# A change to a kernel

A Trainium2 kernel in raw Bass. Each change is traced through the code before it is run; then its result is given, and at the end why.

## The inputs

The reference program's inputs, by name, type and shape:

~~~text
x: float32 [4, 512, 512]
ctx_1024: float32 [4, 512, 256]
g_xattn: float32 [1]
g_ffn: float32 [1]
L0_xattn_in_proj_w: float32 [512, 256]
L0_xattn_conv_w: float32 [512, 4]
L0_xattn_conv_b: float32 [512]
L0_xattn_x_proj_w: float32 [48, 512]
L0_xattn_dt_proj_w: float32 [512, 16]
L0_xattn_dt_proj_b: float32 [512]
L0_xattn_A_log: float32 [512, 16]
L0_xattn_D: float32 [512]
L0_ffn_w_ln1: float32 [512]
L0_ffn_wq: float32 [512, 512]
L0_ffn_bq: float32 [512]
L0_ffn_wk: float32 [512, 512]
L0_ffn_bk: float32 [512]
L0_ffn_wv: float32 [512, 512]
L0_ffn_bv: float32 [512]
L0_ffn_wo: float32 [512, 512]
L0_ffn_w_ln2: float32 [512]
L0_ffn_w_router: float32 [512, 8]
L0_ffn_w_gate_e: float32 [8, 512, 352]
L0_ffn_w_up_e: float32 [8, 512, 352]
L0_ffn_w_down_e: float32 [8, 352, 512]
L0_ffn_w_sh_gate: float32 [512, 1408]
L0_ffn_w_sh_up: float32 [512, 1408]
L0_ffn_w_sh_down: float32 [1408, 512]
L0_ffn_w_sh_eg: float32 [512, 1]
~~~

## The kernel

This version passes the check below. Parts that the changes do not touch are left out, as marked.

~~~python
import numpy as np
from contextlib import ExitStack
import concourse.bass as bass
from concourse import mybir
B, L, H = 4, 512, 512
DC = 256
DI, NS, DR = 512, 16, 16
TAPS = 4
NH, HD = 16, 32
NE, EI, SI = 8, 352, 1408
NU = 12
P = 128
T4 = L // P
KC = H // P
# ... lines 15 to 18 left out
TT = 2 * P
NT = 2 * B * L // TT + NE - 1
NX = B * T4
GW = KC * 2 * EW
DW = NCH * H
ROUTE = 10
# ... lines 25 to 30 stand in the diff
        e.wait_ge(what, n)
def build(nc, x_in, ctx_in, gates_in, w_in_in, chan_in, xproj_in, dtproj_in, watt_in, bqk_in,
# ... lines 33 to 36 left out
    ALU, ACT, AX = mybir.AluOpType, mybir.ActivationFunctionType, mybir.AxisListType
    SCALE = float(HD) ** -0.5
    ctx = ExitStack()
    with ctx:
# ... lines 41 to 47 left out
        ident = keep("ident", [P, P])
        identb = keep("identb", [P, P], bf16)
        mask = keep("mask", [P, P])
        maskb = keep("maskb", [P, P], bf16)
        chan = keep("chan", [P, T4, TAPS + 3 + NS])
        aneg = keep("aneg", [P, T4, NS])
# ... lines 54 to 79 left out
        mid = arena(sa)
        DL = mid("DL", [P, T4, L])
        DU = mid("DU", [P, T4, L])
        ZS = mid("ZS", [P, T4, L])
        YA = mid("YA", [P, T4, L])
# ... lines 85 to 89 left out
        cT = mid("cT", [P, DC // P, L])
        Ct = mid("Ct", [P, T4, NS])
# ... lines 92 to 94 left out
        GB = mid("GB", [P, T4, L])
        TS = GB
        sh = ExitStack()
        HS = arena(sh)("HS", [P, 2, T4, L])
# ... lines 99 to 110 stand in the diff
        wal = mid("wal", [P, KC, 4 * H], f32r)
        sq = ExitStack()
        wraw = arena(sq)("wraw", [P, 2, 4 * H])
        sq.close()
        QK = mid("QK", [P, 2 * T4, L])
        V = mid("V", [P, T4, H])
        bqk = mid("bqk", [P, 2 * T4])
        bvb = mid("bvb", [P, H])
        rope = mid("rope", [P, 2, L])
        perm = mid("perm", [P, P])
# ... lines 121 to 125 left out
        hp2 = mid("hp2", [P, H])
        cth = mid("cth", [P, KC, P], f32r)
# ... lines 128 to 134 stand in the diff
        s3 = ExitStack()
        moe = arena(s3)
# ... lines 137 to 144 left out
        hah0 = moe("hah0", [P, KC, L], f32r)
        hal0 = moe("hal0", [P, KC, L], f32r)
        ft = moe("ft", [P, 2, L])
# ... lines 148 to 181 left out
        s3.close()
        wgr, wdr = (wgr0, wgr1), (wdr0, wdr1)
# ... lines 184 to 192 stand in the diff
        ctx_in_s = sem("ctx_loaded")
        x_ld = [[sem(f"x_loaded{h}_{i}") for i in range(T4)] for h in range(2)]
# ... lines 195 to 203 left out
        dt_mm, dt_abs, dt_rel, dt_e, dt_l = [sem("delta_" + n) for n in ("product", "abs", "relu", "exp", "log")]
        dl_s, du_s = sem("delta_done"), sem("delta_times_u")
        yi_mm, yi_done, zT_ready = sem("du_term_product"), sem("y_started"), sem("z_transposed")
        dA_ready, gb_ready, scan_done = sem("decay_ready"), sem("input_ready"), sem("scan_done")
        hT_ready, y_acc, y_z, x1_done = sem("states_transposed"), sem("y_added"), sem("y_gated"), sem("x1_done")
# ... lines 209 to 213 left out
        v_mm, v_done = sem("v_product"), sem("v_ready")
        qk_mm, qb_ready, rot_mm, rope_c, rope_s, qk_done = [sem(n) for n in
                                                            ("qk_product", "qk_biased", "qk_rotated", "rope_cos", "rope_sin", "qk_ready")]
        s_mm, mx_done, ex_done = sem("scores_ready"), sem("row_max"), sem("exp_ready")
        ri_done, p_done = sem("row_sum_inverse"), sem("probs_normed")
        t_mm, pt_done, pv_mm = sem("probs_transposed"), sem("probs_copied"), sem("pv_ready")
        cth_done, ctl_done = sem("context_hi"), sem("context_lo")
        wo_mm, xl_done, xm_done, xacc_done, sq_done, r2_s, hp2_done = [
            sem(n) for n in ("wo_product", "residual_normed", "residual_done", "residual_summed", "square_sum", "rms2",
                             "h2_scaled")]
        h2_mm, hw_done, h2h_kept, h2l_kept, rt_mm, lg_done = [
# ... lines 225 to 269 left out
        def raw_of(job):
            if job < NSH:
                return 0, job
            i = job - NSH
# ... lines 274 to 282 stand in the diff
                at(sp, xp_mm, T4 * s)
                sp.dma_start(cT[:], ctx_in[s]).then_inc(ctx_in_s, 16)
            def load_x(s, i):
                at(sp, x2_st[i], 16 * (s - 1))
                sp.dma_start(xa[:, s % 2, i, :], x_in[s][:, i, :]).then_inc(x_ld[s % 2][i], 16)
            def load_b_row(s, n):
                at(sp, gb_ready, NB * s + T4 * (n - 1))
                sp.dma_start(BB[:, n % 2, :], b_scratch[s, n:n + 1, :].partition_broadcast(P)
                             ).then_inc(bb_in[n % 2], 16)
# ... lines 292 to 308 left out
            def load_weights(c):
                at(sp, wal_done, c - 1)
                sp.dma_start(wraw[:, c % 2, :], watt_in[:, c, :]).then_inc(wraw_in[c % 2], 16)
# ... lines 312 to 322 left out
            def rows_out(b, i, step):
                t = T4 * b + i
                if step == 0:
                    sp.wait_ge(xacc_done, t + 1)
                    sp.dma_start(x2d[b, :, i, :], xa[:, b % 2, i, :]).then_inc(x2_st[i], 16)
                if step == 1:
                    sp.wait_ge(hp2_done, t + 1)
                    sp.dma_start(h2d[t], hp2[:]).then_inc(h2_st, 16)
                if step == 2:
                    sp.wait_ge(h2l_kept, t + 1)
                    for j, part in enumerate((h2h, h2l)):
                        sp.dma_start(hhd[j, b, :, :, i * P:(i + 1) * P], part[:].bitcast(f32)).then_inc(hh_st, 16)
                    if b + 2 < B:
                        load_x(b + 2, i)
            def round_(b, s):
# ... lines 338 to 340 left out
                if s < B:
                    sp.wait_ge(xd_ready, s + 1)
                    sp.dma_start(b_scratch[s], xd[DR:DR + NS, :]).then_inc(b_stored, 16)
# ... lines 344 to 346 left out
                    for n in range(2):
                        load_b_row(s, n)
# ... lines 349 to 351 left out
                if s == B:
# ... lines 353 to 356 left out
                        load_down(0, c, NE)
                    sp.wait_ge(qk_done, 2 * T4 * B)
# ... lines 359 to 371 stand in the diff
            for step in range(3):
                rows_out(B - 1, T4 - 1, step)
# ... lines 374 to 428 left out
        def _(pe):
            def split_product(out_, parts, rhs_parts, n, wait=lambda k: None):
                for k in range(n):
                    wait(k)
                    for j, (a, b) in enumerate(((0, 0), (0, 1), (1, 0))):
                        mm = nc.tensor.matmul(out_, parts[a](k), rhs_parts[b](k),
                                              start=(k == 0 and j == 0), stop=(k == n - 1 and j == 2))
                return mm
            def inproj(s, et):
# ... lines 438 to 444 left out
                for k in range(DC // P):
                    mm = nc.tensor.matmul(HT[et % 2][:], w_in[:, k, et * P:(et + 1) * P], cT[:, k, :],
                                          start=(k == 0), stop=(k == DC // P - 1))
                mm.then_inc(xp_mm, 1)
            def xdbl(s):
                for et in range(T4):
# ... lines 451 to 453 left out
                    mm = nc.tensor.matmul(HT[0][0:N3, :], xproj[:, et, :], DU[:, et, :],
                                          start=(et == 0), stop=(et == T4 - 1))
                mm.then_inc(xd_mm, 1)
            def du_term(s, tt):
# ... lines 458 to 464 left out
                for et in range(T4):
                    mm = nc.tensor.matmul(HT[(tt + 1) % 2][:, et * P:(et + 1) * P],
                                          DU[:, et, tt * P:(tt + 1) * P], ddiag[:, et, :], start=True, stop=True)
                mm.then_inc(yi_mm, 1)
            def turn_c(s):
                pe.wait_ge(yi_done, T4 * s + 3)
                for tt in range(T4):
                    mm = nc.tensor.transpose(HT[1][:, tt * N3:(tt + 1) * N3], xd[:, tt * P:(tt + 1) * P],
                                             ident[0:N3, 0:N3])
                mm.then_inc(ct_mm, 1)
            def delta(s, et):
# ... lines 476 to 479 left out
                if et > 1:
                    pe.wait_ge(dt_rel, T4 * s + et - 1)
                nc.tensor.matmul(HT[et % 2][:], dtproj[:, et * P:(et + 1) * P], xd[0:DR, :],
                                 start=True, stop=True).then_inc(dt_mm, 1)
            def turn_states(s, q):
                n, tt = divmod(q, T4)
# ... lines 486 to 500 stand in the diff
                    mm = nc.tensor.transpose(HT[tt % 2][:, rt * P:(rt + 1) * P],
                                             ZS[:, rt, tt * P:(tt + 1) * P], ident[:])
                mm.then_inc(zT_ready, 1)
# ... lines 504 to 510 stand in the diff
                mm.then_inc(h1_mm, 1)
            def values(b, tt):
                pe.wait_ge(h1_hi, KC * b + KC)
                pe.wait_ge(h1_lo, KC * b + KC)
                split_product(A[tt][:], [lambda k, w=w: w[:, k, tt * P:(tt + 1) * P] for w in (h1h, h1l)],
                              [lambda k, w=w: w[:, k, 2 * H:3 * H] for w in (wah, wal)], KC).then_inc(v_mm, 1)
            def product(b, m):
                if m < 2:
# ... lines 519 to 565 stand in the diff
                    pe.wait_ge(xm_done, t + 1)
                    pe.wait_ge(hp2_done, t + 1)
                    for k in range(KC):
                        mm = nc.tensor.transpose(WK[:, k * P:(k + 1) * P], hp2[:, k * P:(k + 1) * P], ident[:])
                    mm.then_inc(h2_mm, 1)
                if step == 2:
                    pe.wait_ge(h2h_kept, t + 1)
                    pe.wait_ge(h2l_kept, t + 1)
                    split_product(WK[:, 0:ROUTE], [lambda k, w=w: w[:, k, :] for w in (h2h, h2l)],
                                  [lambda k, w=w: w[:, k, :] for w in (rth, rtl)], KC).then_inc(rt_mm, 1)
            def round_(b, s):
                att, scn = b >= 0, s < B
# ... lines 578 to 601 left out
                for m in range(8):
                    if att:
# ... lines 604 to 606 left out
                    if scn:
# ... lines 608 to 612 left out
                        if 2 <= m < 6:
                            delta(s, m - 2)
# ... lines 615 to 632 stand in the diff
                    for tt in range(T4):
# ... lines 634 to 642 left out
            for step in range(3):
                finish(B - 1, T4 - 1, step)
            def moe_stage():
# ... lines 646 to 651 left out
                def shared_gate_up(s):
# ... lines 653 to 657 left out
                    for up, bk in ((0, FG), (1, FU)):
                        o = up * EW + c * P
                        mm = split_product(bk[s % 2][:],
# ... lines 661 to 746 left out
        def _(act):
# ... lines 748 to 781 left out
            def z_rows(s, rt):
                act.wait_ge(z_norm, 4 * s + 4)
                nc.scalar.activation(ZS[:, rt, :], xa[:, s % 2, rt, :], ACT.Identity,
                                     bias=zst[:, 3, rt:rt + 1], scale=zst[:, 1, rt:rt + 1]).then_inc(z_n, 1)
            def z_tanh(s, rt):
# ... lines 787 to 791 left out
                nc.scalar.activation(TS[:, 2 + rt % 2, :], ZS[:, rt, :], ACT.Tanh, scale=0.5).then_inc(z_t, 1)
            def delta_abs(s, et):
# ... lines 794 to 798 left out
                nc.scalar.activation(TS[:, et, :], HT[et % 2][:], ACT.Abs,
                                     bias=chan[:, et, TAPS + 1:TAPS + 2]).then_inc(dt_abs, 1)
            def delta_exp(s):
                act.wait_ge(dt_abs, T4 * s + T4)
                nc.scalar.activation(TS[:], TS[:], ACT.Exp, scale=-1.0).then_inc(dt_e, 1)
            def delta_log(s, et):
                act.wait_ge(dt_e, s + 1)
# ... lines 806 to 825 stand in the diff
                                     bias=ast[:, b % 2, 9, tt:tt + 1], scale=ast[:, b % 2, 8, tt:tt + 1]
                                     ).then_inc(a_hp, 1)
            def h1_round(b, k):
                act.wait_ge(h1_mm, T4 * b + T4)
                nc.scalar.activation(h1h[:, k, :], A[k][:], ACT.Copy, scale=wln[:, 0, k:k + 1]).then_inc(h1_hi, 1)
            def bias(b, m):
                act.wait_ge(qk_mm, 8 * b + m + 1)
# ... lines 833 to 858 stand in the diff
                if step == 1:
                    act.wait_ge(xm_done, t + 1)
                    at(act, h2_st, 16 * t)
                    nc.scalar.activation(hp2[:], XL[:], ACT.Square, accum_out=ss[:, i:i + 1]).then_inc(sq_done, 1)
                if step == 2:
                    act.wait_ge(r2_s, 3 * t + 3)
                    nc.scalar.activation(hp2[:], XL[:], ACT.Copy, scale=r2[:, 1, i:i + 1]).then_inc(hp2_done, 1)
                if step == 3:
                    act.wait_ge(hw_done, t + 1)
                    at(act, hh_st, 32 * t)
                    nc.scalar.activation(h2h[:], hw, ACT.Copy).then_inc(h2h_kept, 1)
            def round_(b, s):
                att, scn = b >= 0, s < B
# ... lines 872 to 902 left out
                for m in range(8):
                    if att:
                        bias(b, m)
                    if scn:
# ... lines 907 to 915 left out
                if scn:
                    for et in range(T4):
# ... lines 918 to 941 stand in the diff
                    act.wait_ge(wg_in[raw][c], 16 * (n + 1))
                    if c == 0 and 0 < job <= NSH:
                        act.wait_ge(gu_mm, last_step(job - 1))
                    if c == 0 and job > NSH + 1:
                        act.wait_ge(gu_mm, SHARED + NCH * (job - NSH - 1))
                    nc.scalar.activation(wgh[raw][:, c, :], wgr[raw][:, c * 2 * EW:(c + 1) * 2 * EW], ACT.Copy
                                         ).then_inc(wgh_s, 1)
                return part
# ... lines 950 to 959 left out
            def moe_stage():
# ... lines 961 to 972 left out
                def tile_hi(i):
                    if i >= 2:
                        act.wait_ge(gu_mm, SHARED + NCH * (i - 1))
                    for k in range(KC):
                        act.wait_ge(t_tr, 2 * i + k // 2 + 1)
                        nc.scalar.activation(xth[:, i % 2, k, :], TB[k // 2][:, (k % 2) * TT:(k % 2 + 1) * TT], ACT.Copy,
                                             scale=wln[:, 1, k:k + 1]).then_inc(t_xh, 1)
# ... lines 980 to 1039 left out
        def _(dve):
# ... lines 1041 to 1068 left out
            def delta_relu(s, et):
                dve.wait_ge(dt_abs, T4 * s + et + 1)
                nc.vector.tensor_scalar(DL[:, et, :], HT[et % 2][:], chan[:, et, TAPS + 1:TAPS + 2], 0.0,
                                        ALU.add, ALU.max).then_inc(dt_rel, 1)
            def delta_sum(s, et):
                dve.wait_ge(dt_l, T4 * s + et + 1)
                dve.wait_ge(dt_rel, T4 * s + et + 1)
                nc.vector.tensor_tensor(DL[:, et, :], DL[:, et, :], TS[:, et, :], ALU.add).then_inc(dl_s, 1)
            def delta_u(s, et):
# ... lines 1078 to 1080 left out
                nc.vector.scalar_tensor_tensor(DU[:, et, :], DU[:, et, :], 0.5, DL[:, et, :],
                                               ALU.mult, ALU.mult).then_inc(du_s, 1)
            def scan(s, k):
                n, et = blocks(k)
                if k == 0 and s:
                    dve.wait_ge(qk_mm, 8 * s)
                    dve.wait_ge(v_mm, T4 * s)
                if et == 0 and n >= 2:
# ... lines 1089 to 1095 stand in the diff
                if q < T4:
                    dve.wait_ge(yi_done, T4 * s + T4)
# ... lines 1098 to 1104 stand in the diff
                    dve.wait_ge(y_acc, NB * s + NB - T4 + tt + 1)
                    dve.wait_ge(zT_ready, T4 * s + tt + 1)
                    nc.vector.tensor_tensor(YA[:, tt, :], HT[tt % 2][:], YA[:, tt, :], ALU.mult).then_inc(y_z, 1)
                for tt in range(T4):
                    dve.wait_ge(y_z, T4 * s + tt + 1)
                    row = xa[:, s % 2, tt, :]
                    nc.vector.scalar_tensor_tensor(row, YA[:, tt, :], tg[:, 2:3], row, ALU.mult, ALU.add
# ... lines 1112 to 1114 left out
            def h1_rest(b, k):
                dve.wait_ge(h1_hi, KC * b + k + 1)
                nc.vector.scalar_tensor_tensor(h1l[:, k, :], A[k][:], wln[:, 0, k:k + 1], h1h[:, k, :].bitcast(f32),
                                               ALU.mult, ALU.subtract).then_inc(h1_lo, 1)
            def values(b, tt):
                dve.wait_ge(v_mm, T4 * b + tt + 1)
                nc.vector.tensor_tensor(V[:, tt, :], A[tt][:], bvb[:], ALU.add).then_inc(v_done, 1)
            def rope_out(b, m):
                f = SCALE if m < T4 else 1.0
# ... lines 1124 to 1149 stand in the diff
                    nc.vector.tensor_tensor(XL[:], WK[:], XL[:], ALU.add).then_inc(xm_done, 1)
                    dve.wait_ge(xm_done, t + 1)
                    row = xa[:, b % 2, i, :]
                    nc.vector.scalar_tensor_tensor(row, XL[:], tg[:, 1:2], row, ALU.mult, ALU.add
                                                   ).then_inc(xacc_done, 1)
                if step == 2:
                    dve.wait_ge(h2_mm, t + 1)
                    dve.wait_ge(xacc_done, t + 1)
                    nc.vector.tensor_tensor(hw, WK[:].rearrange("p (k t) -> p k t", k=KC),
                                            wln[:, 1, :].unsqueeze(2).broadcast_to([P, KC, P]), ALU.mult
                                            ).then_inc(hw_done, 1)
                if step == 3:
                    dve.wait_ge(rt_mm, t + 1)
# ... lines 1163 to 1170 stand in the diff
                    conv(s, 0)
                if b > 0:
                    finish(b - 1, T4 - 1, 1)
                if scn:
                    conv(s, 1)
                if att:
                    for k in range(KC):
                        h1_rest(b, k)
                if scn:
# ... lines 1180 to 1193 left out
                if scn:
# ... lines 1195 to 1197 left out
                for m in range(8):
                    if att:
                        rope_out(b, m)
                    if scn and 2 <= m < 6:
                        delta_relu(s, m - 2)
                if scn:
                    for et in range(T4):
# ... lines 1205 to 1231 stand in the diff
                raw, _ = raw_of(job)
                for c in range(2):
                    dve.wait_ge(wgh_s, KC * job + c + 1)
                    nc.vector.tensor_tensor(wgl[raw][:, c, :], wgr[raw][:, c * 2 * EW:(c + 1) * 2 * EW],
                                            wgh[raw][:, c, :].bitcast(f32), ALU.subtract).then_inc(glv, 1)
            def low_down(job):
                raw, _ = raw_of(job)
                for c in range(2):
                    dve.wait_ge(wdh_s, NCH * job + c + 1)
                    nc.vector.tensor_tensor(wdl[raw][:, c, :], wdr[raw][:, c * H:(c + 1) * H],
                                            wdh[raw][:, c, :].bitcast(f32), ALU.subtract).then_inc(dlv, 1)
            def moe_stage():
# ... lines 1244 to 1372 left out
                for i in range(NT):
                    more = i + 1 < NT
# ... lines 1375 to 1397 left out
            for et in range(T4):
                nc.vector.tensor_scalar(ddiag[:, et, :], ident[:], chan[:, et, TAPS + 2:TAPS + 3], 0.5,
                                        ALU.mult, ALU.mult).then_inc(ddiag_s, 1)
            for r in range(-1, B):
                if r == 0:
                    dve.wait_ge(attc_in, 80)
                    dve.wait_ge(rt_split, 1)
                    nc.vector.tensor_tensor(rtl[:], rtw[:], rth[:].bitcast(f32), ALU.subtract).then_inc(rt_split, 1)
# ... lines 1406 to 1412 stand in the diff
        def _(pool):
            def z_norms(s):
                pool.wait_ge(z_mv, T4 * s + T4)
                at(pool, z_n, T4 * s)
# ... lines 1417 to 1423 left out
            def driven(s, k):
                n, et = blocks(k)
                if k == 0:
                    pool.wait_ge(dl_s, T4 * s + T4)
                    pool.wait_ge(z_done, T4 * s + T4)
                if n == 0:
                    pool.wait_ge(du_s, T4 * s + et + 1)
                if et == 0:
                    pool.wait_ge(bb_in[n % 2], 16 * (NS // 2 * s + n // 2 + 1))
                at(pool, scan_done, NB * s + k - 3)
                nc.gpsimd.tensor_tensor(GB[:, k % 4, :], DU[:, et, :], BB[:, n % 2, :], ALU.mult).then_inc(gb_ready, 1)
            def rest_weights(c):
                pool.wait_ge(wah_done, c + 1)
                nc.gpsimd.tensor_tensor(wal[:, c, :], wraw[:, c % 2, :], wah[:, c, :].bitcast(f32), ALU.subtract
                                        ).then_inc(wal_done, 1)
# ... lines 1439 to 1456 left out
            def rope_cos(b, m):
                pool.wait_ge(qb_ready, 8 * b + m + 1)
                if m >= 2:
# ... lines 1460 to 1469 stand in the diff
                    pool.wait_ge(sq_done, t + 1)
                    nc.gpsimd.tensor_tensor(r2[:, 2, i:i + 1], ss[:, i:i + 1], perh[:, 0:1], ALU.mult).then_inc(r2_s, 1)
                    pool.wait_ge(r2_s, 3 * t + 1)
                    nc.gpsimd.tensor_tensor(r2[:, 0, i:i + 1], r2[:, 2, i:i + 1], eps6[:, 0:1], ALU.add).then_inc(r2_s, 1)
                    pool.wait_ge(r2_s, 3 * t + 2)
                    nc.gpsimd.tensor_tensor(r2[:, 1, i:i + 1], r2[:, 0, i:i + 1], mhalf[:, 0:1], ALU.pow
                                            ).then_inc(r2_s, 1)
                if step == 1:
                    pool.wait_ge(h2h_kept, t + 1)
                    nc.gpsimd.tensor_tensor(h2l[:], hw, h2h[:].bitcast(f32), ALU.subtract).then_inc(h2l_kept, 1)
            def round_(b, s):
                att, scn = b >= 0, s < B
                if att:
                    norms(b)
                if b > 0:
                    finish(b - 1, T4 - 1, 0)
                    finish(b - 1, T4 - 1, 1)
                if scn:
                    z_norms(s)
                if att:
                    for m in range(8):
                        rope_cos(b, m)
                if scn:
# ... lines 1493 to 1511 stand in the diff
                def part(c):
                    pool.wait_ge(wgh_s, KC * job + c + 1)
                    nc.gpsimd.tensor_tensor(wgl[raw][:, c, :], wgr[raw][:, c * 2 * EW:(c + 1) * 2 * EW],
                                            wgh[raw][:, c, :].bitcast(f32), ALU.subtract).then_inc(glp, 1)
                return part
            def low_down(job):
# ... lines 1518 to 1520 left out
                nc.gpsimd.tensor_tensor(wdl[raw][:, c, :], wdr[raw][:, c * H:(c + 1) * H],
                                        wdh[raw][:, c, :].bitcast(f32), ALU.subtract).then_inc(dlp, 1)
            def moe_stage():
                attention_ended(pool)
                def shared_rest(s):
                    u, b, c = steps[s]
                    pool.wait_ge(f_ah, s + 1)
                    nc.gpsimd.tensor_tensor(fal[:, b % 2, c, :], fa[:, s % 2, :], fah[:, b % 2, c, :].bitcast(f32),
                                            ALU.subtract).then_inc(f_al, 1)
# ... lines 1530 to 1588 left out
    bqk = np.concatenate([a["L0_ffn_bq"].reshape(T4, P).T, a["L0_ffn_bk"].reshape(T4, P).T], axis=1)
# ... lines 1590 to 1608 left out
    rope = np.stack([np.tile(np.concatenate([cos, cos]), (P // HD, 1)),
                     np.tile(np.concatenate([-sin, sin]), (P // HD, 1))], axis=1)
    d = np.arange(P)
    perm = np.zeros((P, P), f)
# ... lines 1613 to 1643 left out
~~~

## The check

Each version is built for the chip and then run in the instruction-level simulator with its race detector on. The run must end, and the outputs must be finite and agree with the reference within bounds. A version can fail by a data race, a semaphore race, a deadlock, NaN or inf, wrong values, a read of memory that it has not written, or a refusal by the build. The simulator fills memory that was never written with NaN and refuses most reads of bytes that still belong to an earlier tile. The race detector takes semaphore waits and drains, with what follows from them, as order. Queue order serves between TensorE's matmuls and transposes, except in the row-tile case below; on another engine it does not order a compute instruction's write after an earlier compute instruction's read, whatever the distance. It also counts as data races, when nothing orders them, two engines on one PSUM bank and 32-partition quadrant, reads included; two matmuls from different row tiles of one tiling mode into one bank and quadrant; and two Pool instructions in which different Q7 cores both read or both write the same 16 partitions, the cores being counted from each operand's start partition. A wait on an engine's compute instruction covers its earlier compute instructions. Most reads of SBUF or PSUM bytes last written under another tensor's name are refused, padding included.

## Change 1, to the kernel above

~~~diff
--- before.py
+++ after.py
@@ -25,6 +25,8 @@
 NB = NS * T4
 N3 = DR + 2 * NS
 UN = T4 * NH
+HG = 4
+NQ = UN // HG
 MASKED = -3.0e38
 def at(e, what, n):
     if n > 0:
@@ -99,12 +101,10 @@
         sh.close()
         h1h = mid("h1h", [P, KC, L], f32r)
         h1l = mid("h1l", [P, KC, L], f32r)
-        DA = mid("DA", [P, 2, L])
-        RS = DA
         BB = mid("BB", [P, 2, L])
-        EX = mid("EX", [P, 2, L])
-        QB = EX
-        PT = mid("PT", [P, 2, L])
+        EX = mid("EX", [P, HG, L])
+        QB, RS = EX[:, 0:2], EX[:, 2:4]
+        PT = mid("PT", [P, HG, L])
         RC = hp1 = PT
         xa = mid("xa", [P, 2, T4, H])
         wah = mid("wah", [P, KC, 4 * H], f32r)
@@ -128,7 +128,7 @@
         ctl = mid("ctl", [P, KC, P], f32r)
         h2h = mid("h2h", [P, KC, P], f32r)
         h2l = mid("h2l", [P, KC, P], f32r)
-        nm, rs, ri = [mid(n, [P, 2]) for n in ("nm", "rs", "ri")]
+        nm, rs, ri = [mid(n, [P, HG]) for n in ("nm", "rs", "ri")]
         ss = mid("ss", [P, T4])
         r2 = mid("r2", [P, 3, T4])
         sa.close()
@@ -184,9 +184,11 @@
         wgh, wgl, wdh, wdl = (wgh0, wgh1), (wgl0, wgl1), (wdh0, wdh1), (wdl0, wdl1)
         bank = [pb(f"bank{k}", [P, L]) for k in range(8)]
         A = bank[0:4]
-        SB, PB = bank[0:2], bank[2:4]
-        CX, WK = bank[4], bank[5]
+        SB = bank[0:4]
+        CX = WK = bank[4]
+        PB = bank[5]
         HT = bank[6:8]
+        DA = bank[7]
         FG, FU, FD = bank[0:2], bank[2:4], bank[4:6]
         TB = bank[6:8]
         const_in, scanw_in, attc_in = sem("const_in"), sem("scan_weights_loaded"), sem("att_consts_loaded")
@@ -274,9 +276,8 @@
             return i % 2, i // 2 + (0 if i % 2 else NSH)
         def blocks(v):
             return divmod(v, T4)
-        def unit(v):
-            i, h = divmod(v, NH)
-            return i, h, h // 4, HD * (h % 4)
+        def quad(q):
+            return divmod(q, NH // HG)
         @block.sync
         def _(sp):
             def load_ctx(s):
@@ -359,13 +360,14 @@
                     sp.wait_ge(v_mm, T4 * B)
                     for j, part in enumerate((hah0, hal0)):
                         sp.dma_start(part[:].bitcast(f32), hhd[j, 0]).then_inc(hh_ld[0], 16)
-                for v in range(0, UN, 4):
-                    if s < B and v // 4 + 2 < NS:
-                        load_b_row(s, v // 4 + 2)
-                    if s == 0 and v in (16, 24):
-                        load_weights(v // 8)
-                    if b >= 0 and v >= NH and v % NH in (4, 8, 12):
-                        rows_out(b, v // NH - 1, v % NH // 4 - 1)
+                for q in range(NQ):
+                    if s < B and q + 2 < NS:
+                        load_b_row(s, q + 2)
+                    if s == 0 and q in (4, 6):
+                        load_weights(q // 2)
+                    i, m = quad(q)
+                    if b >= 0 and i and m:
+                        rows_out(b, i - 1, m - 1)
             begin()
             for r in range(-1, B):
                 round_(r, r + 1)
@@ -486,15 +488,15 @@
                 if tt == 0:
                     pe.wait_ge(scan_done, NB * s + T4 * n + T4)
                 if q:
-                    at(pe, y_acc, NB * s + q - 1)
+                    at(pe, y_acc, NB * s + q)
                 for et in range(T4):
-                    mm = nc.tensor.transpose(HT[tt % 2][:, et * P:(et + 1) * P],
+                    mm = nc.tensor.transpose(HT[0][:, et * P:(et + 1) * P],
                                              HS[:, n % 2, et, tt * P:(tt + 1) * P], ident[:])
                 mm.then_inc(hT_ready, 1)
             def turn_z(s, tt):
                 pe.wait_ge(z_done, T4 * s + T4)
                 if tt < 2:
-                    pe.wait_ge(y_acc, NB * s + NB - 1 + tt)
+                    pe.wait_ge(y_acc, NB * s + NB)
                 else:
                     pe.wait_ge(y_z, T4 * s + tt - 1)
                 for rt in range(T4):
@@ -504,7 +506,6 @@
             def turn_rows(b, tt):
                 if tt == 0:
                     at(pe, ex_done, UN * b)
-                    at(pe, pt_done, UN * b)
                 pe.wait_ge(a_hp, T4 * b + tt + 1)
                 for k in range(KC):
                     mm = nc.tensor.transpose(A[k][:, tt * P:(tt + 1) * P], hp1[:, tt % 2, k * P:(k + 1) * P], ident[:])
@@ -519,47 +520,53 @@
                     at(pe, lg_done, T4 * b)
                 else:
                     pe.wait_ge(qb_ready, 8 * b + m - 1)
-                split_product((CX, WK)[m % 2][:], [lambda k, w=w: w[:, k, m * P:(m + 1) * P] for w in (wah, wal)],
+                split_product((CX, PB)[m % 2][:], [lambda k, w=w: w[:, k, m * P:(m + 1) * P] for w in (wah, wal)],
                               [lambda k, w=w: w[:, k, :] for w in (h1h, h1l)], KC).then_inc(qk_mm, 1)
             def rotate(b, m):
                 pe.wait_ge(qb_ready, 8 * b + m + 1)
                 if m < 2:
-                    pe.wait_ge(v_done, T4 * b + m + 3)
+                    pe.wait_ge(v_done, T4 * b + m + 1)
                 else:
                     pe.wait_ge(rope_s, 8 * b + m - 1)
-                nc.tensor.matmul(PB[m % 2][:], perm[:], QB[:, m % 2, :], start=True, stop=True).then_inc(rot_mm, 1)
-            def scores(b, v):
-                i, h, m, r = unit(v)
+                nc.tensor.matmul(A[m % 2][:], perm[:], QB[:, m % 2, :], start=True, stop=True).then_inc(rot_mm, 1)
+            def scores(b, q):
+                i, m = quad(q)
                 W = P * (i + 1)
-                if v == 0:
+                if q == 0:
                     pe.wait_ge(v_done, T4 * b + T4)
                     pe.wait_ge(qk_done, 8 * b + 8)
-                at(pe, ex_done, UN * b + v - 1)
-                nc.tensor.matmul(SB[v % 2][:, 0:W], QK[r:r + HD, m, i * P:(i + 1) * P], QK[r:r + HD, 4 + m, 0:W],
-                                 start=True, stop=False)
-                nc.tensor.matmul(SB[v % 2][:, W - P:W], identb[:], maskb[:], start=False, stop=True).then_inc(s_mm, 1)
+                at(pe, ex_done, UN * b + HG * q)
+                for a in range(HG):
+                    r = HD * a
+                    nc.tensor.matmul(SB[a][:, 0:W], QK[r:r + HD, m, i * P:(i + 1) * P], QK[r:r + HD, 4 + m, 0:W],
+                                     start=True, stop=False)
+                for a in range(HG):
+                    nc.tensor.matmul(SB[a][:, W - P:W], identb[:], maskb[:], start=False, stop=True).then_inc(s_mm, 1)
             def turn(b, v):
-                i = v // NH
+                q, a = divmod(v, HG)
+                i, m = quad(q)
                 pe.wait_ge(p_done, UN * b + v + 1)
-                at(pe, pt_done, UN * b + v - 1)
+                at(pe, pt_done, UN * b + v)
                 for kb in range(i + 1):
-                    mm = nc.tensor.transpose(PB[v % 2][:, kb * P:(kb + 1) * P], EX[:, v % 2, kb * P:(kb + 1) * P],
-                                             ident[:])
+                    mm = nc.tensor.transpose(PB[:, kb * P:(kb + 1) * P], EX[:, a, kb * P:(kb + 1) * P], ident[:])
                 mm.then_inc(t_mm, 1)
-            def weigh(b, v):
-                i, h, m, r = unit(v)
-                pe.wait_ge(pt_done, UN * b + v + 1)
-                if h == 0:
-                    at(pe, ctl_done, T4 * b + i)
+            def weigh(b, q):
+                i, m = quad(q)
+                pe.wait_ge(pt_done, UN * b + HG * (q + 1))
+                at(pe, ctl_done, NQ * b + q)
+                if i and m < 3:
+                    pe.wait_ge((xm_done, hw_done, lg_done)[m], T4 * b + i)
                 for kb in range(i + 1):
-                    mm = nc.tensor.matmul(CX[r:r + HD, m * P:(m + 1) * P], V[:, kb, h * HD:(h + 1) * HD],
-                                          PT[:, v % 2, kb * P:(kb + 1) * P], start=(kb == 0), stop=(kb == i))
+                    for a in range(HG):
+                        h = HG * m + a
+                        mm = nc.tensor.matmul(CX[HD * a:HD * (a + 1), 0:P], V[:, kb, h * HD:(h + 1) * HD],
+                                              PT[:, a, kb * P:(kb + 1) * P], start=(kb == 0), stop=(kb == i))
                 mm.then_inc(pv_mm, 1)
             def finish(b, i, step):
                 t = T4 * b + i
+                pe.wait_ge(ctl_done, HG * (t + 1) + (step if i < T4 - 1 else 0))
                 if step == 0:
                     at(pe, lg_done, t)
-                    pe.wait_ge(ctl_done, t + 1)
                     split_product(WK[:], [lambda k, w=w: w[:, k, :] for w in (cth, ctl)],
                                   [lambda k, w=w: w[:, k, 3 * H:4 * H] for w in (wah, wal)], KC).then_inc(wo_mm, 1)
                 if step == 1:
@@ -615,18 +622,19 @@
                 if att:
                     rotate(b, 7)
                     scores(b, 0)
-                    scores(b, 1)
-                for v in range(UN):
+                for q in range(NQ):
+                    i, m = quad(q)
+                    if att and q + 1 < NQ:
+                        scores(b, q + 1)
+                    for a in range(HG):
+                        if att:
+                            turn(b, HG * q + a)
+                        if scn and q:
+                            turn_states(s, T4 * (q - 1) + a)
+                        if att and a == 1 and i and m < 3:
+                            finish(b, i - 1, m)
                     if att:
-                        turn(b, v)
-                        if v + 2 < UN:
-                            scores(b, v + 2)
-                    if scn and v >= T4:
-                        turn_states(s, v - T4)
-                    if att:
-                        weigh(b, v)
-                        if v >= NH and v % NH in (0, 6, 10):
-                            finish(b, v // NH - 1, (0, 6, 10).index(v % NH))
+                        weigh(b, q)
                 if scn:
                     for q in range(NB - T4, NB):
                         turn_states(s, q)
@@ -806,20 +814,19 @@
                 nc.scalar.activation(TS[:, et, :], TS[:, et, :], ACT.Ln, bias=1.0).then_inc(dt_l, 1)
             def decay(s, k):
                 n, et = blocks(k)
+                if k == 0:
+                    act.wait_ge(dt_rel, T4 * s + T4)
                 if n == 0:
                     act.wait_ge(dl_s, T4 * s + et + 1)
-                    if k < 2 and s:
-                        act.wait_ge(qk_done, 8 * s)
-                at(act, scan_done, NB * s + k - 1)
-                nc.scalar.activation(DA[:, k % 2, :], DL[:, et, :], ACT.Exp, scale=aneg[:, et, n:n + 1]
-                                     ).then_inc(dA_ready, 1)
+                at(act, scan_done, NB * s + k)
+                nc.scalar.activation(DA[:], DL[:, et, :], ACT.Exp, scale=aneg[:, et, n:n + 1]).then_inc(dA_ready, 1)
             def round_weights(c):
                 act.wait_ge(wraw_in[c % 2], 16 * (c // 2 + 1))
                 nc.scalar.activation(wah[:, c, :], wraw[:, c % 2, :], ACT.Copy).then_inc(wah_done, 1)
             def rows(b, tt):
                 if tt == 0:
                     act.wait_ge(a_norm, 10 * b + 10)
-                    at(act, pv_mm, UN * b)
+                    at(act, pv_mm, NQ * b)
                 if tt >= 2:
                     act.wait_ge(h1_mm, T4 * b + tt - 1)
                 nc.scalar.activation(hp1[:, tt % 2, :], xa[:, b % 2, tt, :], ACT.Identity,
@@ -833,26 +840,29 @@
                 if m >= 2:
                     act.wait_ge(rot_mm, 8 * b + m - 1)
                     act.wait_ge(rope_c, 8 * b + m - 1)
-                nc.scalar.activation(QB[:, m % 2, :], (CX, WK)[m % 2][:], ACT.Identity, bias=bqk[:, m:m + 1]
+                nc.scalar.activation(QB[:, m % 2, :], (CX, PB)[m % 2][:], ACT.Identity, bias=bqk[:, m:m + 1]
                                      ).then_inc(qb_ready, 1)
             def probs(b, v):
-                W = P * (v // NH + 1)
+                q, a = divmod(v, HG)
+                W = P * (quad(q)[0] + 1)
                 act.wait_ge(mx_done, UN * b + v + 1)
-                at(act, t_mm, UN * b + v - 1)
-                nc.scalar.activation(EX[:, v % 2, 0:W], SB[v % 2][:, 0:W], ACT.Exp, bias=nm[:, v % 2:v % 2 + 1],
-                                     accum_out=rs[:, v % 2:v % 2 + 1]).then_inc(ex_done, 1)
+                at(act, t_mm, UN * b + v - HG + 1)
+                nc.scalar.activation(EX[:, a, 0:W], SB[a][:, 0:W], ACT.Exp, bias=nm[:, a:a + 1],
+                                     accum_out=rs[:, a:a + 1]).then_inc(ex_done, 1)
             def keep_turned(b, v):
-                W = P * (v // NH + 1)
+                q, a = divmod(v, HG)
+                W = P * (quad(q)[0] + 1)
                 act.wait_ge(t_mm, UN * b + v + 1)
-                at(act, pv_mm, UN * b + v - 1)
-                nc.scalar.activation(PT[:, v % 2, 0:W], PB[v % 2][:, 0:W], ACT.Copy).then_inc(pt_done, 1)
+                at(act, pv_mm, NQ * b + q)
+                nc.scalar.activation(PT[:, a, 0:W], PB[:, 0:W], ACT.Copy).then_inc(pt_done, 1)
+            def context(b, q):
+                i, m = quad(q)
+                act.wait_ge(pv_mm, NQ * b + q + 1)
+                at(act, wo_mm, T4 * b + i)
+                nc.scalar.activation(cth[:, m, :], CX[:, 0:P], ACT.Copy).then_inc(cth_done, 1)
             def finish(b, i, step):
                 t = T4 * b + i
                 if step == 0:
-                    act.wait_ge(pv_mm, UN * b + NH * (i + 1))
-                    at(act, wo_mm, t)
-                    nc.scalar.activation(cth[:], CX[:].rearrange("p (k t) -> p k t", k=KC), ACT.Copy
-                                         ).then_inc(cth_done, 1)
                     at(act, h2l_kept, t)
                     nc.scalar.activation(XL[:], xa[:, b % 2, i, :], ACT.Identity, bias=ast[:, b % 2, 2, i:i + 1],
                                          scale=ast[:, b % 2, 1, i:i + 1]).then_inc(xl_done, 1)
@@ -918,24 +928,50 @@
                         delta_log(s, et)
                     decay(s, 0)
                 if att:
-                    probs(b, 0)
-                for v in range(UN):
-                    if att and v >= NH and v % NH == 0:
-                        finish(b, v // NH - 1, 0)
-                    if att and v + 1 < UN:
-                        probs(b, v + 1)
-                    if scn and v + 1 < NB:
-                        decay(s, v + 1)
+                    for a in range(HG):
+                        probs(b, a)
+                for q in range(NQ):
+                    i, m = quad(q)
+                    k, v, w = T4 * q, HG * q, HG * (q + 1)
+                    more = att and q + 1 < NQ
+                    if att and q:
+                        context(b, q - 1)
+                    if att and i and m < 3:
+                        finish(b, i - 1, (0, 2, 3)[m])
                     if att:
                         keep_turned(b, v)
-                        if v >= NH and v % NH in (3, 5, 9):
-                            finish(b, v // NH - 1, 1 + (3, 5, 9).index(v % NH))
-                    if s == 0 and v % 8 == 7 and v // 8 < KC:
-                        round_weights(v // 8)
-                    if s == B and 20 <= v < 20 + KC:
-                        split_gate_up(0)(v - 20)
-                    if s == B and v == 20 + KC:
+                    if scn:
+                        decay(s, k + 1)
+                    if more:
+                        probs(b, w)
+                    if att:
+                        keep_turned(b, v + 1)
+                    if more:
+                        probs(b, w + 1)
+                    if scn:
+                        decay(s, k + 2)
+                    if att:
+                        keep_turned(b, v + 2)
+                    if more:
+                        probs(b, w + 2)
+                    if att:
+                        keep_turned(b, v + 3)
+                    if more:
+                        probs(b, w + 3)
+                    if scn:
+                        decay(s, k + 3)
+                    if att and i and m == 0:
+                        finish(b, i - 1, 1)
+                    if scn and k + 4 < NB:
+                        decay(s, k + 4)
+                    if s == 0 and q % 2 and q // 2 < KC:
+                        round_weights(q // 2)
+                    if s == B and 5 <= q < 5 + KC:
+                        split_gate_up(0)(q - 5)
+                    if s == B and q == 5 + KC:
                         split_down(0)
+                if att:
+                    context(b, NQ - 1)
             def split_gate_up(job):
                 raw, n = raw_of(job)
                 def part(c):
@@ -1089,7 +1125,7 @@
                     dve.wait_ge(hT_ready, NB * s + T4 * (n - 1))
                 dve.wait_ge(gb_ready, NB * s + k + 1)
                 dve.wait_ge(dA_ready, NB * s + k + 1)
-                nc.vector.tensor_tensor_scan(HS[:, n % 2, et, :], DA[:, k % 2, :], GB[:, k % 4, :],
+                nc.vector.tensor_tensor_scan(HS[:, n % 2, et, :], DA[:], GB[:, k % 4, :],
                                              0.0, ALU.mult, ALU.add).then_inc(scan_done, 1)
             def add_state(s, q):
                 n, tt = divmod(q, T4)
@@ -1098,7 +1134,7 @@
                 else:
                     dve.wait_ge(y_acc, NB * s + q - T4 + 1)
                 dve.wait_ge(hT_ready, NB * s + q + 1)
-                nc.vector.scalar_tensor_tensor(YA[:, tt, :], HT[tt % 2][:], Ct[:, tt, n:n + 1], YA[:, tt, :],
+                nc.vector.scalar_tensor_tensor(YA[:, tt, :], HT[0][:], Ct[:, tt, n:n + 1], YA[:, tt, :],
                                                ALU.mult, ALU.add).then_inc(y_acc, 1)
             def scan_out(s):
                 for tt in range(T4):
@@ -1124,26 +1160,28 @@
                 dve.wait_ge(rot_mm, 8 * b + m + 1)
                 if m >= 2:
                     dve.wait_ge(qk_done, 8 * b + m - 1)
-                nc.vector.scalar_tensor_tensor(RS[:, m % 2, :], PB[m % 2][:], f, rope[:, 1, :],
+                nc.vector.scalar_tensor_tensor(RS[:, m % 2, :], A[m % 2][:], f, rope[:, 1, :],
                                                ALU.mult, ALU.mult).then_inc(rope_s, 1)
                 dve.wait_ge(rope_s, 8 * b + m + 1)
                 dve.wait_ge(rope_c, 8 * b + m + 1)
                 nc.vector.scalar_tensor_tensor(QK[:, m, :], RC[:, m % 2, :], f, RS[:, m % 2, :],
                                                ALU.mult, ALU.add).then_inc(qk_done, 1)
             def row_max(b, v):
-                W = P * (v // NH + 1)
+                q, a = divmod(v, HG)
+                W = P * (quad(q)[0] + 1)
                 dve.wait_ge(s_mm, UN * b + v + 1)
-                nc.vector.tensor_reduce(nm[:, v % 2:v % 2 + 1], SB[v % 2][:, 0:W], AX.X, ALU.max, negate=True
-                                        ).then_inc(mx_done, 1)
-            def invert(b, v):
-                dve.wait_ge(ex_done, UN * b + v + 1)
-                nc.vector.reciprocal(ri[:, v % 2:v % 2 + 1], rs[:, v % 2:v % 2 + 1]).then_inc(ri_done, 1)
+                nc.vector.tensor_reduce(nm[:, a:a + 1], SB[a][:, 0:W], AX.X, ALU.max, negate=True).then_inc(mx_done, 1)
+            def invert(b, p):
+                a = 2 * p % HG
+                dve.wait_ge(ex_done, UN * b + 2 * p + 2)
+                nc.vector.reciprocal(ri[:, a:a + 2], rs[:, a:a + 2]).then_inc(ri_done, 1)
+            def context(b, q):
+                i, m = quad(q)
+                dve.wait_ge(cth_done, NQ * b + q + 1)
+                nc.vector.tensor_tensor(ctl[:, m, :], CX[:, 0:P], cth[:, m, :].bitcast(f32), ALU.subtract
+                                        ).then_inc(ctl_done, 1)
             def finish(b, i, step):
                 t = T4 * b + i
-                if step == 0:
-                    dve.wait_ge(cth_done, t + 1)
-                    nc.vector.tensor_tensor(ctl[:], CX[:].rearrange("p (k t) -> p k t", k=KC),
-                                            cth[:].bitcast(f32), ALU.subtract).then_inc(ctl_done, 1)
                 if step == 1:
                     dve.wait_ge(wo_mm, t + 1)
                     dve.wait_ge(xl_done, t + 1)
@@ -1163,8 +1201,6 @@
                     nc.vector.tensor_copy(lg[:, t, :], WK[:, 0:ROUTE]).then_inc(lg_done, 1)
             def round_(b, s):
                 att, scn = b >= 0, s < B
-                if b > 0:
-                    finish(b - 1, T4 - 1, 0)
                 if att:
                     row_stats(b)
                 if scn:
@@ -1205,27 +1241,51 @@
                         delta_sum(s, et)
                         delta_u(s, et)
                 if att:
-                    row_max(b, 0)
-                    row_max(b, 1)
-                    invert(b, 0)
-                for v in range(UN):
-                    if att and v >= NH and v % NH == 0:
-                        finish(b, v // NH - 1, 0)
+                    for a in range(HG):
+                        row_max(b, a)
+                    for p in range(2):
+                        invert(b, p)
+                for q in range(NQ):
+                    i, m = quad(q)
+                    k, w = T4 * q, HG * (q + 1)
+                    more = att and q + 1 < NQ
                     if scn:
-                        scan(s, v)
-                    if att and v + 1 < UN:
-                        invert(b, v + 1)
-                    if att and v + 2 < UN:
-                        row_max(b, v + 2)
-                    if scn and v > T4:
-                        add_state(s, v - T4 - 1)
-                    if att and v >= NH and v % NH in (2, 8, 12):
-                        finish(b, v // NH - 1, 1 + (2, 8, 12).index(v % NH))
-                    if s == B and v == 26:
+                        scan(s, k)
+                    if att and q:
+                        context(b, q - 1)
+                    if more:
+                        row_max(b, w)
+                        row_max(b, w + 1)
+                    if scn and q:
+                        add_state(s, k - 4)
+                    if scn:
+                        scan(s, k + 1)
+                    if more:
+                        row_max(b, w + 2)
+                        row_max(b, w + 3)
+                    if scn and q:
+                        add_state(s, k - 3)
+                    if scn:
+                        scan(s, k + 2)
+                    if scn and q:
+                        add_state(s, k - 2)
+                    if more:
+                        invert(b, w // 2)
+                    if att and i and m < 3:
+                        finish(b, i - 1, m + 1)
+                    if scn:
+                        scan(s, k + 3)
+                    if scn and q:
+                        add_state(s, k - 1)
+                    if more:
+                        invert(b, w // 2 + 1)
+                    if s == B and q == 7:
                         low_gate_up(0)
                         low_down(0)
-                if scn:
-                    for q in range(NB - T4 - 1, NB):
+                if att:
+                    context(b, NQ - 1)
+                if scn:
+                    for q in range(NB - T4, NB):
                         add_state(s, q)
                     scan_out(s)
             def low_gate_up(job):
@@ -1406,7 +1466,7 @@
                     dve.wait_ge(zfill, 16)
                     dve.wait_ge(wal_done, KC)
                 round_(r, r + 1)
-            for step in range(4):
+            for step in range(1, 4):
                 finish(B - 1, T4 - 1, step)
             moe_stage()
         @block.gpsimd
@@ -1460,10 +1520,11 @@
                     pool.wait_ge(qk_done, 8 * b + m - 1)
                 nc.gpsimd.tensor_tensor(RC[:, m % 2, :], QB[:, m % 2, :], rope[:, 0, :], ALU.mult).then_inc(rope_c, 1)
             def norm_probs(b, v):
-                W = P * (v // NH + 1)
-                pool.wait_ge(ri_done, UN * b + v + 1)
-                nc.gpsimd.tensor_tensor(EX[:, v % 2, 0:W], EX[:, v % 2, 0:W],
-                                        ri[:, v % 2:v % 2 + 1].broadcast_to([P, W]), ALU.mult).then_inc(p_done, 1)
+                q, a = divmod(v, HG)
+                W = P * (quad(q)[0] + 1)
+                pool.wait_ge(ri_done, UN // 2 * b + v // 2 + 1)
+                nc.gpsimd.tensor_tensor(EX[:, a, 0:W], EX[:, a, 0:W], ri[:, a:a + 1].broadcast_to([P, W]), ALU.mult
+                                        ).then_inc(p_done, 1)
             def finish(b, i, step):
                 t = T4 * b + i
                 if step == 0:
@@ -1493,19 +1554,34 @@
                     driven(s, 0)
                     driven(s, 1)
                 if att:
-                    norm_probs(b, 0)
-                for v in range(UN):
-                    if scn and v + 2 < NB:
-                        driven(s, v + 2)
-                    if att and v + 1 < UN:
-                        norm_probs(b, v + 1)
-                    if att and v >= NH and v % NH in (4, 10):
-                        finish(b, v // NH - 1, (4, 10).index(v % NH))
-                    if s == 0 and v % 8 == 7 and v // 8 < KC:
-                        rest_weights(v // 8)
-                    if s == B and 24 <= v < 26:
-                        low_gate_up(0)(v - 22)
-                    if s == B and v == 26:
+                    for a in range(HG):
+                        norm_probs(b, a)
+                for q in range(NQ):
+                    i, m = quad(q)
+                    k, w = T4 * q + 2, HG * (q + 1)
+                    more = att and q + 1 < NQ
+                    for a in range(2):
+                        if scn and k + a < NB:
+                            driven(s, k + a)
+                    if att and i and m == 2:
+                        finish(b, i - 1, 1)
+                    if att and i and m == 1:
+                        finish(b, i - 1, 0)
+                    if scn and k + 2 < NB:
+                        driven(s, k + 2)
+                    if more:
+                        norm_probs(b, w)
+                        norm_probs(b, w + 1)
+                    if scn and k + 3 < NB:
+                        driven(s, k + 3)
+                    if more:
+                        norm_probs(b, w + 2)
+                        norm_probs(b, w + 3)
+                    if s == 0 and q % 2 and q // 2 < KC:
+                        rest_weights(q // 2)
+                    if s == B and 6 <= q < 8:
+                        low_gate_up(0)(q - 4)
+                    if s == B and q == 8:
                         low_down(0)
             def low_gate_up(job):
                 raw, _ = raw_of(job)
~~~

### Trace

1. The diff, hunk by hunk.
 - Constants: HG=4, NQ=UN//HG=16 (UN=64).
 - SBUF: DA leaves SBUF; EX and PT grow to [P,4,L]; QB is EX slots 0-1 and RS is EX slots 2-3; nm, rs and ri get 4 columns.
 - PSUM: SB is banks 0-3, CX=WK is bank 4, PB is bank 5, HT is banks 6-7, DA is bank 7.
 - Sync: load_b_row, load_weights and rows_out are re-indexed by q.
 - PE: turn_states uses HT[0] only; turn_z waits, product, rotate, scores, turn, weigh and finish change; the main loop runs over q.
 - ACT: decay, bias, probs, keep_turned and the new context; the loop is re-ordered, with split_gate_up and split_down at new trips.
 - DVE: scan, add_state, rope_out, row_max, paired invert, context; loop re-ordered, low_gate_up and low_down at q==7.
 - Pool: norm_probs on pairs, loop re-ordered, rest_weights and the low parts at new trips.

2. DA in bank 7. Does a PE write to HT[1] meet ACT's decay? `decay` at k==0 waits `dt_rel, T4*s+T4`, so every delta product in HT has been read by both ACT (dt_abs precedes dt_rel) and DVE. turn_states now stays in HT[0]. turn_z at tt=1 waits `y_acc, NB*s+NB`, which needs the last hT_ready, which needs scan_done NB*s+64. Decay k waits scan_done NB*s+k, so one buffer holds. ACT may write fp32 to PSUM, and the scan has DA as its only PSUM input. This closes. The delta entry waits (476-479) are left out.

3. EX sharing. Does RS in slots 2-3 meet probs? Probs v=2 waits mx_done, from s_mm, from scores(0), which waits `qk_done, 8*b+8`; both RS and QB have been read by then. In the other direction, rope_out waits rot_mm, issued on PE after all turns of the previous batch; the Trainium skill states that matmuls complete in program order. Closed.

4. Slot reuse at v=36 (q=9, a=0). Probs waits t_mm 36-4+1=33, so turn(32) has read EX slot 0; turn(32) followed p_done 33, so ri was read too. nm: row_max(36) follows scores(9), which waits ex_done 36. invert(18) has a=36%4=0 and writes two columns; norm_probs(36) waits ri_done 19, and invert(18) is the nineteenth increment. The counts agree.

5. Bank 4, shared by CX and WK. For i=1: weigh(4) waits ctl_done 4 and xm_done 1; finish step 0 waits ctl_done 4*(0+1)+0=4; step 1 waits 5, hence context(4) has been read; weigh(5) waits hw_done; weigh(6) waits lg_done. The four heads write quadrants 32a, with K=128 in one row group. The Trainium skill says a first_mm clears only the written quadrants of the bank, so the interleaved groups stand.

6. Scores: row tile a always writes bank a, so no two row tiles share a bank. The mask product follows with the full row group, and s_mm gains four per quad. Closed.

7. Ordinary trip q=4 of the loops. PE issues scores(5), which needs ex_done 20, from ACT trip 3. ACT does keep_turned(16), decay(17), then probs(20), which waits mx_done 21; DVE issues row_max(20) in its own trip 4, near its start. add_state(12) waits hT_ready 13, issued by PE after turn(16). No cycle here. The essential fact is that ACT trip q needs DVE trip q to have begun.

8. First round, s==0: round_weights and rest_weights at q=1,3,5,7 with c=0..3; SP loads c=2 at q=4 after wal_done 1 (Pool q=1), and c=3 at q=6 after wal_done 2 (Pool q=3). It runs through.

9. Last round, b=3, s==B, so att is true and scn false. Do the expert-weight pieces fit the new trips? ACT:
 `if s == B and 5 <= q < 5 + KC: split_gate_up(0)(q - 5)`
 `if s == B and q == 5 + KC: split_down(0)`.
 KC=512//128=4, so the gate pieces fall at the ends of q=5,6,7,8, and split_down at the end of q=9.
 DVE: `if s == B and q == 7: low_gate_up(0)` then `low_down(0)`.
 low_gate_up waits wgh_s 1 and 2, given by ACT q=5 and q=6. That passes.
 low_down waits `wdh_s, NCH * job + c + 1`, that is 1 and 2 for job 0.

10. Who raises wdh_s to 1? By name and by its partner wgh_s, the ACT split_down; its body (950-959) is left out, but it is what produces wdh[0], which low_down reads. So DVE stands at the end of its trip 7 until ACT ends its trip 9.

11. Can ACT reach the end of trip 9 with DVE standing there? ACT trip 8 has v=32, w=36, more true. context(7) needs pv_mm for q=7; weigh(7) needs ctl_done 48+7 and DVE did context(6) in trip 7, so it passes. finish(1,0) passes. keep_turned(32) needs turn(32); scores(9) before it needs ex_done for 36 heads, given by ACT trip 7; norm_probs(32) needs invert(16), done in DVE trip 7. It passes. Then `probs(b, w)` is probs(3,36) and waits `mx_done, UN*3+37`.

12. The increment for that count comes from row_max(3,36), in DVE trip q=8 (w=4*(8+1)=36), which lies behind low_down(0) in the DVE queue. ACT waits for DVE trip 8, DVE waits for ACT trip 9. Could an earlier trip supply it? DVE trip 7 issues row_max(32..35) only, and mx_done stops at UN*3+36. The old placing had ACT split_down at v=24 and DVE at v==26, the producer two heads ahead; the new one puts the consumer two quads before the producer. The cycle holds on every schedule.

13. Remaining places. Pool low_gate_up at q=6,7 takes c=2,3 after ACT q=7,8; the norm_probs(32..35) issued before it in trip 7 do not depend on it, so Pool alone adds no cycle. SBUF grows by 4 KiB plus a few bytes; the total cannot be formed, with many buffers left out.

14. Weighing: the PSUM sharing and slot counts close. The one certain fault is the crossed wait in the last attention round, DVE low_down at q==7 against ACT split_down at q==9, reached on every schedule before any output is complete. The forecast is a hang.

Verdict before the run: it deadlocks (chance of passing: 4 in 100).

### Result

The version deadlocked.

~~~text
DeadlockException: Deadlock detected!
simulate(): machine quiescent with 25 timeline(s) still parked — deadlock:
  core 0 I-14563: parked on SemWait { wait: SyncWait { sync_type: semaphore, id: 175, ant_name: Some("row_max"), wait_mode: sem_ge_imm, wait_value: Some(229), wait_reg: None }, receive_overhead_ns: 4 }
  core 0 I-19379: parked on SemWait { wait: SyncWait { sync_type: semaphore, id: 224, ant_name: Some("down_hi"), wait_mode: sem_ge_imm, wait_value: Some(1), wait_reg: None }, receive_overhead_ns: 7 }
  core 0 I-22406: parked on SemWait { wait: SyncWait { sync_type: semaphore, id: 221, ant_name: Some("gate_up_hi"), wait_mode: sem_ge_imm, wait_value: Some(4), wait_reg: None }, receive_overhead_ns: 35 }
[cut]
~~~

## Trying a fix

Steps 10 to 12 found it: ACT's probs(3,36) parks at row_max 229 = 3*64+37, DVE's low_down at down_hi 1; gate_up_hi 4 is Pool's q == 7 piece. The message is cut. Pool's q == 8 low_down slips likewise: ACT finish(3,1,2) at q == 9 needs Pool's later r2_s.

~~~diff
--- before.py
+++ after.py
@@ -1280,5 +1280,5 @@
                     if more:
                         invert(b, w // 2 + 1)
-                    if s == B and q == 7:
+                    if s == B and q == 10:
                         low_gate_up(0)
                         low_down(0)
@@ -1582,5 +1582,5 @@
                     if s == B and 6 <= q < 8:
                         low_gate_up(0)(q - 4)
-                    if s == B and q == 8:
+                    if s == B and q == 10:
                         low_down(0)
             def low_gate_up(job):
~~~

ACT ends trip 9 with inputs that DVE and Pool give in trips up to 9, row_max(40..43) and r2_s included, so both low_down calls at q == 10 wait on nothing behind themselves. Counts stay the same. The Pool wait value is in a left-out body, likely 3. The remaining risk is a hidden overlay fault: removing DA shifts BB and EX under the expert buffers, whose placing is left out. Chance of passing: 77 in 100.

The patched version passed the check.

The run confirms that the patched version ends with right values and no race; the overlay risk in the forecast did not show. It was not run on a chip. The patch cures: it moves two trips and touches no wait, giving up only the earlier placing of this weight work. The Pool hunk was not run alone, and its cycle rests on left-out lines, the body of Pool's `low_down` and of `split_down`.

## Why change 1 failed

The rule comes from the code's waits and the Trainium skill's strict FIFO queues for these engines: a wait parks everything behind it, so a consumer must not stand ahead of work that its producer needs first.

The old kernel kept to it: ACT's `split_down(0)` stood at v=24, and the `low_down(0)` of DVE and Pool at v=26. The waits themselves form the cycle, so a chip would hang too.

The trace in hindsight. The forecast was right. Steps 9 to 12 decided it. Step 13 is false in "so Pool alone adds no cycle": it tested only `low_gate_up`. Pool's `low_down(0)` at `q == 8` forms a second cycle with ACT's trip 9, whose `finish(b, i - 1, 2)` waits `r2_s` 3*13+3=42; no run tested it alone. Step 14's "The one certain fault" undercounts for the same reason: two crossings, subject to the unprinted Pool wait. The patched version lacks both. Step 10 inferred the producer of `wdh_s` from names, since the body of `split_down` is left out; the parked "down_hi" wait fits it. Step 2 left the delta entry waits open; the deadlock did not settle them, and the patched version passed with them unchanged.

To carry over. When a loop is re-blocked and side work moves with it, list for each engine the trip of every producer and consumer of that side work, and check that no consumer's queue position precedes main-loop work its producer's engine needs to reach the producing trip. Do it for every consuming engine.
